# A change to a kernel

A Trainium2 kernel in raw Bass. Each change is traced through the code before it is run; then its result is given, and at the end why.

## The inputs

From the reference program:

~~~python
kernel_name = 'mk_seq_postln_d1_jaxref_r8_6d6125'
~~~

The reference program's inputs, by name, type and shape:

~~~text
L0_attn_x: float32 [16, 512, 128]
L0_attn_w_qkv: float32 [384, 128]
L0_attn_w_proj: float32 [128, 128]
L0_attn_q_norm_w: float32 [8]
L0_attn_k_norm_w: float32 [8]
L0_ffn_w_q: float32 [2048, 128]
L0_ffn_keys: float32 [8, 32, 2, 128]
L0_ffn_expert_down: float32 [1024, 128]
L0_ffn_expert_up: float32 [1024, 128]
L0_ffn_norm_w: float32 [128]
~~~

## The kernel

This version passes the check below. Parts that the changes do not touch are left out, as marked.

~~~python
import concourse.bass as bass
from concourse import mybir
from contextlib import ExitStack
from itertools import islice
class Signal:
    def __init__(self, sem, per_batch, seed=0):
        self.sem, self.per_batch, self.seed = sem, per_batch, seed
    def value(self, b, n):
        assert self.seed + n >= 1 or (isinstance(b, int) and b * self.per_batch + self.seed + n >= 1)
        return b * self.per_batch + (self.seed + n)
def attention_then_peer_layer(nc, x, w_qkv, w_proj, q_norm_w, k_norm_w, w_q, keys, expert_down, expert_up,
                              norm_w, rope_table, out):
    fp32, bf16, fp16, u16, i32 = (
        mybir.dt.float32, mybir.dt.bfloat16, mybir.dt.float16, mybir.dt.uint16, mybir.dt.int32)
    ALU, ACT, AX = mybir.AluOpType, mybir.ActivationFunctionType, mybir.AxisListType
    P = 128
    BATCH, T, D = x.shape
    NT = T // P
    NH, HD = 16, 8
    NPAIR = NH // 2
    SLOTS = 8
    SCALE = float(HD) ** -0.5
    H, NK, TOPK = keys.shape[0], keys.shape[1], 8
    NEXP = expert_down.shape[0]
    NHI = NEXP // P
    NCAND = 20
    SAFE_SCORE = 64.0
    LN_EPS, RMS_EPS = 1e-5, 1e-6
    NEG = -1e30
    KC_AT = [0, 512, 1024, 896]
    PCOLS = 1280
    UNITS = 5 * 2
    NG = NH // 4
    ctx = ExitStack()
    with ctx:
        def sb(name, shape, dt):
            return ctx.enter_context(nc.sbuf_tensor(name, shape, dt))
        def pb(name):
            return ctx.enter_context(nc.psum_tensor(name, [P, 512], fp32))
        def sem(name):
            return ctx.enter_context(nc.semaphore(name))
        ident = sb("ident", [P, P], fp32)
        ident_b = sb("ident_b", [P, P], bf16)
        causal = sb("causal", [P, P], bf16)
        cand_no = sb("cand_no", [P, NCAND, TOPK], u16)
        wqkvT = sb("wqkvT", [P, 3 * D], fp32)
        wprojT = sb("wprojT", [P, D], fp32)
        simW = sb("simW", [P, 2, H, NK], fp32)
        downT = sb("downT", [P, NEXP], fp32)
        up = sb("up", [P, NHI, D], fp32)
        normw = sb("normw", [P, 1], fp32)
        far = sb("far", [P, 1], i32)
        cosw = sb("cosw", [P, NT, 2, HD], fp32)
        sinw = sb("sinw", [P, NT, 2, HD], fp32)
        spare_out = sb("spare_out", [1, 2], fp32)
        xa = sb("xa", [P, NT, D], fp32)
        xr = sb("xr", [P, NT, D], fp32)
        xT = sb("xT", [P, T], fp32)
        qk_a = sb("qk_a", [P, 2, 2, NH, HD], fp32)
        qk_n = sb("qk_n", [P, 2, 2, NH, HD], fp32)
        qk_u = sb("qk_u", [P, 2, 2, NH, HD], fp32)
        qk_ms = sb("qk_ms", [P, 64 + NT], fp32)
        qk_rs = sb("qk_rs", [P, 64 + NT], fp32)
        qk_t = sb("qk_t", [P, 64 + NT], fp32)
        stack = sb("stack", [P, 2, 2, NH, SLOTS, HD], bf16)
        qT = sb("qT", [P, NPAIR, T], bf16)
        kT = [sb("kT_even", [P, NPAIR, T], bf16), sb("kT_odd", [P, NPAIR, T], bf16)]
        vp = sb("vp", [P, NT, NH, HD + 1], fp32)
        prob = sb("prob", [P, 4, PCOLS], fp32)
        xn = sb("xn", [P, T], fp32)
        rden = sb("rden", [P, NT, 4], fp32)
        r2 = sb("r2", [P, NT, D], fp32)
        o = r2[:, :, :].rearrange("p t (h d) -> p t h d", h=NH)
        r1 = xr
        stats = sb("stats", [P, NT, 6], fp32)
        mv = [sb("mv1", [P, NT, 2], fp32), sb("mv2", [P, NT, 2], fp32)]
        var = sb("var", [P, 2, NT], fp32)
        rs = sb("rs", [P, 2, NT], fp32)
        rs_t = sb("rs_t", [P, 2, NT], fp32)
        y_new = sb("y_new", [P, NT, D], fp32)
        y = sb("y", [P, NT, D], fp32)
        yi = sb("yi", [P, NT, D], fp32)
        oT = oTn = yi[:, :, :].rearrange("p t d -> p (t d)")
        sims = sb("sims", [P, 2, 2, H, NK], fp32)
        topv = sb("topv", [P, NT, 2, H, TOPK], fp32)
        topi = sb("topi", [P, NT, 2, H, TOPK], u16)
        i12 = sb("i12", [P, 2, H, TOPK], fp16)
        candv = sb("candv", [P, 2, H, NCAND], fp32)
        cande = sb("cande", [P, 2, H, NCAND], fp16)
        fsel = sb("fsel", [P, NT, H, TOPK], fp32)
        psel = sb("psel", [P, 2, H, TOPK], u16)
        gat = sb("gat", [P, 2, H, NCAND, TOPK], fp16)
        qk_r = gat[:, :, :, :, :].rearrange("p a h c k -> p (a h c k)").bitcast(fp32)[:, 0:512]\
            .rearrange("p (s t h d) -> p s t h d", s=2, t=2, h=NH)
        esel = sb("esel", [P, NT, H * TOPK], fp32)
        eint = sb("eint", [P, 2, P], u16)
        elo = sb("elo", [P, 2, P], u16)
        ehi = sb("ehi", [P, 2, P], u16)
        wpart = sb("wpart", [P, 3, 2, P], bf16)
        wrest = sb("wrest", [P, 2, P], fp32)
        onehot = sb("onehot", [P, P, 2, P], bf16)
        hot_hi = sb("hot_hi", [P, NHI, 2 * P], bf16)
        whot = sb("whot", [P, 3, 2, NHI, P], bf16)
        hid = sb("hid", [P, NHI, T], fp32)
        tmp = onehot[:, :, :, :].rearrange("p a b c -> p (a b c)").bitcast(fp32)
        wq_raw = tmp[:, 0:2048].rearrange("p (g d) -> p g d", g=16)
        keys_raw = tmp[:, 2048:2560].rearrange("p (c s d) -> p c s d", c=2, s=2)
        keysT = tmp[:, 2560:3072]
        wqkv_raw = tmp[:, 3072:3456].rearrange("p (g d) -> p g d", g=3)
        wproj_raw = tmp[:, 3456:3584]
        down_raw = tmp[:, 3584:4608].rearrange("p (g d) -> p g d", g=8)
        rope = tmp[:, 4608:4640].rearrange("p (t c d) -> p t c d", t=NT, c=2)
        qkw = tmp[:, 4640:4656].rearrange("p (s d) -> p s d", s=2)
        qkw_sq = tmp[:, 4656:4672].rearrange("p (s d) -> p s d", s=2)
        pair_sq = tmp[:, 4672:4680].rearrange("p (s d) -> p s d", s=2)
        score_sq = tmp[:, 4680:4684]
        most_sq = tmp[:, 4684:4685]
        peak, peak_rest = (x[:, 0:64].rearrange("p (t h) -> p t h", t=NT) for x in (qk_t, qk_ms))
        shift = qk_u[:, :, :, :, :].rearrange("p s t h d -> p (s t h d)").bitcast(bf16)\
            .rearrange("p (h c d) -> p h c d", h=NH, c=SLOTS)
        S = [pb("S0"), pb("S1")]
        OV = pb("OV")
        A = pb("A")
        F = [pb("F0"), pb("F1")]
        G = [pb("G0"), pb("G1")]
        def stacked(bank):
            return bank[:, :].bitcast(bf16).rearrange("p (j t) -> p j t", j=NPAIR)
        w_loaded, const_done, zero_done = sem("w_loaded"), sem("const_done"), sem("zero_done")
        set_tr, set_ev, set_mm, set_w = sem("set_tr"), sem("set_ev"), sem("set_mm"), sem("set_w")
        waits_passed = sem("waits_passed")
        ROOT_STEPS = 11
        def signal(name, per_batch, seed=0):
            return Signal(sem(name), per_batch, seed)
        xa_loaded = signal("xa_loaded", 16)
        xr_loaded = signal("xr_loaded", 16)
        out_stored = signal("out_stored", 16, 48)
        a_ready = signal("a_ready", 6)
        c_ready = signal("c_ready", 13)
        xT_done = signal("xT_done", 1)
        sq_done = signal("sq_done", NT)
        v_done = signal("v_done", NT)
        ms_done = signal("ms_done", 2)
        qroot = signal("qroot", 2 * (1 + ROOT_STEPS))
        qn_done = signal("qn_done", 2)
        rope_done = signal("rope_done", 8)
        rot_done = signal("rot_done", 4, 1)
        first_done = signal("first_done", 2)
        rest_done = signal("rest_done", 2)
        second_done = signal("second_done", 2)
        stack_done = signal("stack_done", 2, 1)
        qT_done = signal("qT_done", NT)
        kT_done = signal("kT_done", NT)
        s_ready = signal("s_ready", NG * UNITS)
        exp_done = signal("exp_done", NG * UNITS, 2)
        pv_done = signal("pv_done", NG, 1)
        oT_done = signal("oT_done", NG, 1)
        rden_done = signal("rden_done", NG)
        o_done = signal("o_done", NG)
        oTn_done = signal("oTn_done", 1)
        ln1 = signal("ln1", 5 + ROOT_STEPS, 5 + ROOT_STEPS)
        yi_done = signal("yi_done", 1)
        f_ready = signal("f_ready", 14)
        xn_done = signal("xn_done", 1)
        sims_done = signal("sims_done", NT, 1)
        topv_done = signal("topv_done", NT)
        top1_done = signal("top1_done", NT, 2)
        i12_done = signal("i12_done", NT)
        cand_done = signal("cand_done", NT, 1)
        fsel_done = signal("fsel_done", NT)
        top2_done = signal("top2_done", NT)
        hotc_done = signal("hotc_done", NT)
        gat_done = signal("gat_done", 2 * NT)
        esel_done = signal("esel_done", NT)
        hid_done = signal("hid_done", NHI, 2)
        dec = signal("dec", 4, 4)
        hot_done = signal("hot_done", 3)
        g_ready = signal("g_ready", 8)
        g_free = signal("g_free", 8, 2)
        ffn_ready = signal("ffn_ready", 1)
        ln2 = signal("ln2", 4, 3 * 4)
        root_alone = signal("root_alone", ROOT_STEPS)
        kept = signal("kept", 1, 1)
        out_ready = signal("out_ready", 1)
        seeded = [out_stored, sims_done, hid_done, kept, rot_done, stack_done, exp_done, pv_done, oT_done, ln1, dec, ln2, cand_done, top1_done, g_free]
        peak_ready = signal("peak_ready", NT * NH)
        peak_done = signal("peak_done", NT * NH)
        shift_steps = signal("shift_steps", 1 + 4 * NT)
        shift_turned = signal("shift_turned", NT)
        shift_added = signal("shift_added", NT)
        bound_steps = sem("bound_steps")
        A_USES = [(f"o{g}", [(o_done, g + 1)]) for g in range(NG)]
        A_USES += [("oTn", [(oTn_done, 1)]), ("proj", [(ln1, 1)])]
        C_USES = [("xT", [(xT_done, 1)])]
        C_USES += [(f"qkv{t}", [(v_done, t + 1)]) for t in range(NT)]
        for t in range(NT):
            C_USES += [(f"Q{t}", [(qT_done, t + 1)]), (f"K{t}", [(kT_done, t + 1)])]
        F_USES = [("xn", [(xn_done, 1)])]
        F_USES += [(f"sims{t}", [(sims_done, t + 1)]) for t in range(NT)]
        F_USES += [("sel", [(dec, 2)])]
        F_USES += [(f"hid{c}", [(hid_done, c + 1)]) for c in range(NHI)]
        def pass_wait(eng):
            eng.sem_inc(waits_passed, 1)
        def number(uses, use):
            return [name for name, _ in uses].index(use)
        def wait_read(eng, b, uses, i):
            for s, n in uses[i][1]:
                eng.wait_ge(s.sem, s.value(b, n - s.per_batch if i < 0 else n))
        def a_filled(b, use):
            return a_ready.value(b, number(A_USES, use) + 1)
        def wait_a_empty(eng, b, use):
            wait_read(eng, b, A_USES, number(A_USES, use) - 1)
        def bank_c(use):
            return S[number(C_USES, use) % 2]
        def c_filled(b, use):
            return c_ready.value(b, number(C_USES, use) + 1)
        def wait_c_empty(eng, b, use):
            i = number(C_USES, use) - 2
            if i < 0:
                eng.wait_ge(exp_done.sem, exp_done.value(b, 0))
            else:
                wait_read(eng, b, C_USES, i)
        def bank_f(use):
            return F[number(F_USES, use) % 2]
        def f_filled(b, use):
            return f_ready.value(b, number(F_USES, use) + 1)
        def wait_f_empty(eng, b, use):
            wait_read(eng, b, F_USES, number(F_USES, use) - 2)
        SCORES = [[(0, 0, 0)], [(0, 1, 0), (0, 3, 384)], [(0, 2, 0), (1, 2, 256)],
                  [(1, 0, 0)], [(1, 1, 0), (1, 3, 384)]]
        SIMS_UNIT = 4
        SELECTION_STEP = 34
        WEIGHT_STEPS = list(range(1, 9)) + list(range(13, 29))
# ... lines 233 to 249 left out
            def load_xa(b):
                sp.dma_start(xa[:, :, :], x[b].rearrange("(t p) d -> p t d", p=P)).then_inc(xa_loaded.sem, 16)
            def load_xr(b):
                sp.dma_start(xr[:, :, :], x[b].rearrange("(t p) d -> p t d", p=P)).then_inc(xr_loaded.sem, 16)
            def store(b):
                sp.wait_ge(out_ready.sem, out_ready.value(b, 1))
                sp.dma_start(out[b].rearrange("(t p) d -> p t d", p=P), r2[:, :, :]).then_inc(out_stored.sem, 16)
            def next_xa(b):
                sp.wait_ge(c_ready.sem, c_filled(b, "xT"))
                load_xa(b + 1)
            def next_xr(b):
                sp.wait_ge(ln1.sem, ln1.value(b, ln1.per_batch))
                load_xr(b + 1)
# ... lines 263 to 272 left out
            store(BATCH - 4)
            next_xr(BATCH - 2)
            for b in range(BATCH - 3, BATCH):
                store(b)
            sp.wait_ge(out_stored.sem, out_stored.value(BATCH - 1, 16))
        @block.gpsimd
        def _(pool):
            pool.memset(ident[:, :], 0.0).then_inc(zero_done, 1)
            pool.memset(ident_b[:, :], 0.0).then_inc(zero_done, 1)
            pool.memset(causal[:, :], 0.0).then_inc(zero_done, 1)
            pool.wait_ge(zero_done, 3)
            for m in (ident, ident_b):
                pool.affine_select(out=m[:, :], in_=m[:, :], compare_op=ALU.not_equal, fill=1.0, base=0,
                                   pattern=[[-1, P]], channel_multiplier=1).then_inc(const_done, 1)
            pool.affine_select(out=causal[:, :], in_=causal[:, :], compare_op=ALU.is_ge, fill=NEG, base=0,
                               pattern=[[1, P]], channel_multiplier=-1).then_inc(const_done, 1)
            pool.iota(cand_no[:, :, :], pattern=[[1, NCAND], [0, TOPK]], base=0, channel_multiplier=0).then_inc(const_done, 1)
            pool.wait_ge(const_done, 4)
            def rotate(b, half):
                pool.wait_ge(qn_done.sem, qn_done.value(b, half + 1))
                pool.wait_ge(stack_done.sem, stack_done.value(b, half))
                for i in range(2):
                    for dst, tab in ((qk_a, cosw), (qk_u, sinw)):
                        w = tab[:, 2 * half + i].unsqueeze(2).to_broadcast([P, 2, NH, HD])
                        pool.tensor_tensor(dst[:, :, i], qk_n[:, :, i], w, ALU.mult).then_inc(rope_done.sem, 1)
                pool.wait_ge(rope_done.sem, rope_done.value(b, 4 * half + 4))
                a, u, r = (x[:, :, :, :, :].rearrange("p s t h d -> p (s t h) d") for x in (qk_a, qk_u, qk_r))
                pool.tensor_tensor(r[:, :, 0:4], a[:, :, 0:4], u[:, :, 4:8], ALU.subtract).then_inc(rot_done.sem, 1)
                pool.tensor_tensor(r[:, :, 4:8], a[:, :, 4:8], u[:, :, 0:4], ALU.add).then_inc(rot_done.sem, 1)
            def split(b, half):
                st = stack[:, :, :, :, :, :].rearrange("p s t h c d -> p (s t h) c d")
                u, r = (x[:, :, :, :, :].rearrange("p s t h d -> p (s t h) d") for x in (qk_u, qk_r))
                pool.wait_ge(first_done.sem, first_done.value(b, half + 1))
                pool.tensor_tensor(u, r, st[:, :, 2, :], ALU.subtract).then_inc(rest_done.sem, 1)
                pool.wait_ge(second_done.sem, second_done.value(b, half + 1))
                pool.tensor_tensor(st[:, 0:32, 4, :], u[:, 0:32], st[:, 0:32, 5, :], ALU.subtract)
                pool.tensor_tensor(st[:, 32:64, 0, :], u[:, 32:64], st[:, 32:64, 5, :], ALU.subtract)\
                    .then_inc(stack_done.sem, 1)
            def candidates(b, t):
                pool.wait_ge(top1_done.sem, top1_done.value(b, t + 1))
                pool.wait_ge(cand_done.sem, cand_done.value(b, t))
                pass_wait(pool)
                for side, scale in enumerate((NK, 1)):
                    last = pool.tensor_scalar(i12[:, side], topi[:, t, side], float(scale), None, ALU.mult)
                last.then_inc(i12_done.sem, 1)
                pool.wait_ge(i12_done.sem, i12_done.value(b, t + 1))
                last = None
                for dst, one, two in ((candv, topv[:, t, 0], topv[:, t, 1]), (cande, i12[:, 0], i12[:, 1])):
                    c = dst[:, t % 2]
                    pool.tensor_tensor(c[:, :, 0:8], one[:, :, 0:1].to_broadcast([P, H, 8]), two, ALU.add)
                    pool.tensor_tensor(c[:, :, 8:12], one[:, :, 1:2].to_broadcast([P, H, 4]), two[:, :, 0:4],
                                       ALU.add)
                    pool.tensor_tensor(c[:, :, 12:16].rearrange("p h (a b) -> p h a b", a=2),
                                       one[:, :, 2:4].unsqueeze(3).to_broadcast([P, H, 2, 2]),
                                       two[:, :, 0:2].unsqueeze(2).to_broadcast([P, H, 2, 2]), ALU.add)
                    last = pool.tensor_tensor(c[:, :, 16:20], one[:, :, 4:8],
                                              two[:, :, 0:1].to_broadcast([P, H, 4]), ALU.add)
                last.then_inc(cand_done.sem, 1)
            def gather(b, t):
                pool.wait_ge(hotc_done.sem, hotc_done.value(b, t + 1))
                g = gat[:, t % 2]
                pool.tensor_tensor(g, g, cande[:, t % 2].unsqueeze(3).to_broadcast([P, H, NCAND, TOPK]), ALU.mult)\
                    .then_inc(gat_done.sem, 1)
                pool.wait_ge(gat_done.sem, gat_done.value(b, 2 * t + 1))
                pool.tensor_tensor(g[:, :, 0:10], g[:, :, 0:10], g[:, :, 10:20], ALU.add)\
                    .then_inc(gat_done.sem, 1)
            def keep_rows(b):
                pool.wait_ge(ln1.sem, ln1.value(b, ln1.per_batch))
                pool.wait_ge(ln2.sem, ln2.value(b, 1 - ln2.per_batch))
                pass_wait(pool)
                pool.tensor_copy(y[:, :, :], y_new[:, :, :]).then_inc(kept.sem, 1)
            def iteration(b, late, older, nxt):
                if late is not None:
                    candidates(late, 0)
                    candidates(late, 1)
                    gather(late, 0)
                    candidates(late, 2)
                    gather(late, 1)
                    candidates(late, 3)
                    gather(late, 2)
                    gather(late, 3)
                if nxt is not None:
                    for half in range(2):
                        rotate(nxt, half)
                        split(nxt, half)
                if late is not None:
                    keep_rows(late)
            iteration(None, None, None, 0)
            iteration(0, None, None, 1)
            iteration(1, 0, None, 2)
            with pool.Fori(2, BATCH - 1) as b:
                iteration(b, b - 1, b - 2, b + 1)
            iteration(BATCH - 1, BATCH - 2, BATCH - 3, None)
            iteration(None, BATCH - 1, BATCH - 2, None)
            iteration(None, None, BATCH - 1, None)
        @block.scalar
        def _(act):
            act.wait_ge(w_loaded, 160)
            spare_in = normw[0:1, 0:1]
            def normed(b):
                act.wait_ge(f_ready.sem, f_filled(b, "xn"))
                bank = bank_f("xn")
                act.activation(xn[:, :], bank[:, :], ACT.Copy, scale=normw[:, 0:1]).then_inc(xn_done.sem, 1)
            def similarities(b, t):
                act.wait_ge(f_ready.sem, f_filled(b, f"sims{t}"))
                act.wait_ge(top1_done.sem, top1_done.value(b, t - 1))
                bank = bank_f(f"sims{t}")
                act.activation(sims[:, t % 2].rearrange("p s h k -> p (s h k)"), bank[:, :], ACT.Copy)\
                    .then_inc(sims_done.sem, 1)
            def hidden(b, c):
                act.wait_ge(f_ready.sem, f_filled(b, f"hid{c}"))
                bank = bank_f(f"hid{c}")
                act.activation(hid[:, c, :], bank[:, :], ACT.Gelu).then_inc(hid_done.sem, 1)
            def taken_qkv(b, t):
                act.wait_ge(c_ready.sem, c_filled(b, f"qkv{t}"))
                bank = bank_c(f"qkv{t}")
                act.wait_ge(rot_done.sem, rot_done.value(b, t // 2 * 2))
                sides = bank[:, 0:2 * D].rearrange("p (s h d) -> p s h d", s=2, h=NH)
                act.activation(qk_a[:, :, t % 2], sides, ACT.Square)
                act.activation(qk_n[:, :, t % 2], sides, ACT.Copy).then_inc(sq_done.sem, 1)
                act.activation(vp[:, t, :, 0:HD], bank[:, 2 * D:3 * D].rearrange("p (h d) -> p h d", h=NH), ACT.Copy)\
                    .then_inc(v_done.sem, 1)
            def first_parts(b, half):
                st = stack[:, :, :, :, :, :].rearrange("p s t h c d -> p (s t h) c d")
                r = qk_r[:, :, :, :, :].rearrange("p s t h d -> p (s t h) d").unsqueeze(2)\
                    .to_broadcast([P, 64, 3, HD])
                act.wait_ge(rot_done.sem, rot_done.value(b, 2 * half + 2))
                act.activation(st[:, 0:32, 0:3, :], r[:, 0:32], ACT.Copy)
                act.activation(st[:, 32:64, 2:5, :], r[:, 32:64], ACT.Copy).then_inc(first_done.sem, 1)
            def second_parts(b, half):
                st = stack[:, :, :, :, :, :].rearrange("p s t h c d -> p (s t h) c d")
                u = qk_u[:, :, :, :, :].rearrange("p s t h d -> p (s t h) d").unsqueeze(2)\
                    .to_broadcast([P, 64, 2, HD])
                act.wait_ge(rest_done.sem, rest_done.value(b, half + 1))
                act.activation(st[:, 0:32, 3:6:2, :], u[:, 0:32], ACT.Copy)
                act.activation(st[:, 32:64, 1:6:4, :], u[:, 32:64], ACT.Copy).then_inc(second_done.sem, 1)
            def transposed(b, t):
                act.wait_ge(c_ready.sem, c_filled(b, f"Q{t}"))
                act.activation(qT[:, :, t * P:(t + 1) * P], stacked(bank_c(f"Q{t}")), ACT.Copy)\
                    .then_inc(qT_done.sem, 1)
                act.wait_ge(c_ready.sem, c_filled(b, f"K{t}"))
                src = stacked(bank_c(f"K{t}"))
                act.activation(kT[0][0:64, :, t * P:(t + 1) * P], src[0:64], ACT.Copy)
                act.activation(kT[1][64:128, :, t * P:(t + 1) * P], src[64:128], ACT.Copy).then_inc(kT_done.sem, 1)
            def exps(b, g, units):
                act.wait_ge(pv_done.sem, pv_done.value(b, g))
                for u in units:
                    n = g * UNITS + u
                    act.wait_ge(s_ready.sem, s_ready.value(b, n + 1))
                    h = 2 * (u // 5)
                    src = S[n % 2][:, :]
                    if u % 5 == 2:
                        dst = prob[:, h:h + 2, KC_AT[2]:KC_AT[2] + 256]
                        src = src.rearrange("p (h n) -> p h n", h=2)
                    else:
                        h, at = (h + u % 5 // 3, 0 if u % 5 in (0, 3) else 512)
                        dst = prob[:, h, at:at + 512]
                    act.activation(dst, src, ACT.Exp, scale=SCALE).then_inc(exp_done.sem, 1)
            def attended(b, g):
                act.wait_ge(pv_done.sem, pv_done.value(b, g + 1))
                if g:
                    act.wait_ge(a_ready.sem, a_filled(b, f"o{g - 1}"))
                act.activation(oT, OV[:, :], ACT.Copy).then_inc(oT_done.sem, 1)
            def iteration(b, late, older, nxt):
                for g in range(NG):
                    if b is not None:
                        exps(b, g, range(4))
                        if g:
                            attended(b, g - 1)
                        exps(b, g, range(4, SIMS_UNIT + 2))
                    if late is not None and g < 2:
                        similarities(late, 2 + g)
                    if b is not None:
                        exps(b, g, range(SIMS_UNIT + 2, UNITS))
                if b is not None:
                    attended(b, NG - 1)
                if nxt is not None:
                    act.wait_ge(c_ready.sem, c_filled(nxt, "xT"))
                    act.activation(xT[:, :], bank_c("xT")[:, :], ACT.Copy).then_inc(xT_done.sem, 1)
                    taken_qkv(nxt, 0)
                    taken_qkv(nxt, 1)
                if b is not None:
                    act.wait_ge(a_ready.sem, a_filled(b, "oTn"))
                    act.activation(oTn, A[:, :], ACT.Copy).then_inc(oTn_done.sem, 1)
                if late is not None:
                    act.activation(spare_out[:, 0:1], spare_in[:, :], ACT.Gelu)
                if nxt is not None:
                    first_parts(nxt, 0)
                    taken_qkv(nxt, 2)
                    taken_qkv(nxt, 3)
                if late is not None:
                    hidden(late, 0)
                    hidden(late, 1)
                if nxt is not None:
                    second_parts(nxt, 0)
                if late is not None:
                    for c in range(2, NHI):
                        hidden(late, c)
                if nxt is not None:
                    transposed(nxt, 0)
                    transposed(nxt, 1)
                if b is not None:
                    normed(b)
                if nxt is not None:
                    first_parts(nxt, 1)
                if b is not None:
                    similarities(b, 0)
                if nxt is not None:
                    second_parts(nxt, 1)
                if b is not None:
                    similarities(b, 1)
                if nxt is not None:
                    act.activation(spare_out[:, 1:2], spare_in[:, :], ACT.Exp)
                    transposed(nxt, 2)
                    transposed(nxt, 3)
            iteration(None, None, None, 0)
            iteration(0, None, None, 1)
            iteration(1, 0, None, 2)
            with act.Fori(2, BATCH - 1) as b:
                iteration(b, b - 1, b - 2, b + 1)
            iteration(BATCH - 1, BATCH - 2, BATCH - 3, None)
            iteration(None, BATCH - 1, BATCH - 2, None)
            iteration(None, None, BATCH - 1, None)
        @block.tensor
        def _(pe):
            pe.wait_ge(w_loaded, 160)
            pe.wait_ge(const_done, 4)
            raw = ([wqkv_raw[:, g, :] for g in range(3)] + [wproj_raw] + [down_raw[:, g, :] for g in range(8)]
                   + [keys_raw[:, c, s, :] for s in range(2) for c in range(2)])
            for bank, quad in zip((S[0], S[1], OV, A), range(4)):
                for i in range(4):
                    last = nc.tensor.transpose(bank[:, i * P:(i + 1) * P], raw[4 * quad + i], ident[:, :])
                last.then_inc(set_tr, 1)
            pe.wait_ge(set_ev, 4)
            for s in range(2):
                for h in range(H):
                    col = (s * H + h) * NK
                    last = nc.tensor.matmul(G[0][:, col:col + NK], wq_raw[:, 2 * h + s, :],
                                            keysT[:, col:col + NK], start=True, stop=True)
            last.then_inc(set_mm, 1)
            pe.wait_ge(set_w, 1)
            pe.wait_ge(bound_steps, 5)
            far_scores = pe.value_load(far[0:1, 0:1], min_val=0, max_val=1)
            def transpose_x(b):
                pe.wait_ge(xa_loaded.sem, xa_loaded.value(b, 16))
                wait_c_empty(pe, b, "xT")
                for t in range(NT):
                    last = nc.tensor.transpose(bank_c("xT")[:, t * P:(t + 1) * P], xa[:, t, :], ident[:, :])
                last.then_inc(c_ready.sem, 1)
            def project_qkv(b, t):
                if t == 0:
                    pe.wait_ge(xT_done.sem, xT_done.value(b, 1))
                wait_c_empty(pe, b, f"qkv{t}")
                nc.tensor.matmul(bank_c(f"qkv{t}")[:, 0:3 * D], xT[:, t * P:(t + 1) * P], wqkvT[:, :], start=True, stop=True)\
                    .then_inc(c_ready.sem, 1)
            def transpose_stack(b, t):
                pe.wait_ge(stack_done.sem, stack_done.value(b, t // 2 + 1))
                for side, use in enumerate("QK"):
                    wait_c_empty(pe, b, f"{use}{t}")
                    st = stack[:, side, t % 2].rearrange("p (j h) s d -> p j (h s d)", h=2)
                    for j in range(NPAIR):
                        last = nc.tensor.transpose(stacked(bank_c(f"{use}{t}"))[:, j, :], st[:, j, :], ident_b[:, :])
                    last.then_inc(c_ready.sem, 1)
            def shift_by_maxima(b):
                pe.wait_ge(kT_done.sem, kT_done.value(b, NT))
                wait_a_empty(pe, b, "o0")
                for t in range(NT):
                    keys_up_to = (t + 1) * P
                    for h in range(NH):
                        n = t * NH + h
                        if n:
                            pe.wait_ge(peak_done.sem, peak_done.value(b, n))
                        nc.tensor.matmul(A[:, 0:keys_up_to], qT[:, h // 2, t * P:keys_up_to],
                                         kT[h % 2][:, h // 2, 0:keys_up_to], start=True, stop=False,
                                         skip_group_check=True)
                        nc.tensor.matmul(A[:, t * P:keys_up_to], causal[:, :], ident_b[:, :], start=False,
                                         stop=True, skip_group_check=True).then_inc(peak_ready.sem, 1)
                pe.wait_ge(peak_done.sem, peak_done.value(b, NT * NH))
                for t in range(NT):
                    pe.wait_ge(shift_steps.sem, shift_steps.value(b, 1 + 4 * (t + 1)))
                    if t:
                        pe.wait_ge(shift_added.sem, shift_added.value(b, t))
                    st = shift.rearrange("p (j h) c d -> p j (h c d)", h=2)
                    for j in range(NPAIR):
                        last = nc.tensor.transpose(stacked(A)[:, j, :], st[:, j, :], ident_b[:, :])
                    last.then_inc(shift_turned.sem, 1)
                pe.wait_ge(shift_added.sem, shift_added.value(b, NT))
            def scores(b, g, units):
                if g == 0:
                    pe.wait_ge(kT_done.sem, kT_done.value(b, NT))
                for u in units:
                    n = g * UNITS + u
                    pe.wait_ge(exp_done.sem, exp_done.value(b, n - 1))
                    j = 2 * g + u // 5
                    bank = S[n % 2]
                    for half, kc, col in SCORES[u % 5]:
                        pe_k = kT[half][:, j, kc * P:(kc + 1) * P]
                        nc.tensor.matmul(bank[:, col:col + T - kc * P], pe_k, qT[:, j, kc * P:T],
                                         start=True, stop=False, skip_group_check=True)
                        last = nc.tensor.matmul(bank[:, col:col + P], ident_b[:, :], causal[:, :],
                                                start=False, stop=True, skip_group_check=True)
                    last.then_inc(s_ready.sem, 1)
            def attend(b, g):
                pe.wait_ge(exp_done.sem, exp_done.value(b, (g + 1) * UNITS))
                pe.wait_ge(oT_done.sem, oT_done.value(b, g))
                if g == 0:
                    pe.wait_ge(ln2.sem, ln2.value(b, 1 - 3 * ln2.per_batch))
                for kc in range(NT):
                    for i in range(4):
                        last = nc.tensor.matmul(
                            OV[32 * i:32 * i + HD + 1, kc * P:T], vp[:, kc, 4 * g + i, :],
                            prob[:, i, KC_AT[kc]:KC_AT[kc] + T - kc * P], start=(kc == 0), stop=(kc == NT - 1),
                            skip_group_check=True)
                last.then_inc(pv_done.sem, 1)
            def transpose_o(b, g):
                pe.wait_ge(oT_done.sem, oT_done.value(b, g + 1))
                wait_a_empty(pe, b, f"o{g}")
                for t in range(NT):
                    last = nc.tensor.transpose(A[:, t * P:(t + 1) * P], oT[:, t * P:(t + 1) * P], ident[:, :])
                last.then_inc(a_ready.sem, 1)
            def turn_outputs(b):
                pe.wait_ge(o_done.sem, o_done.value(b, NG))
                wait_a_empty(pe, b, "oTn")
                for t in range(NT):
                    last = nc.tensor.transpose(A[:, t * P:(t + 1) * P],
                                               o[:, t].rearrange("p h d -> p (h d)"), ident[:, :])
                last.then_inc(a_ready.sem, 1)
            def project_out(b):
                pe.wait_ge(oTn_done.sem, oTn_done.value(b, 1))
                wait_a_empty(pe, b, "proj")
                for t in range(NT):
                    last = nc.tensor.matmul(A[:, t * P:(t + 1) * P], oTn[:, t * P:(t + 1) * P], wprojT[:, :],
                                            start=True, stop=True)
                last.then_inc(a_ready.sem, 1)
            def project_similarities(b, t):
                bank = bank_f(f"sims{t}")
                wait_f_empty(pe, b, f"sims{t}")
                pe.wait_ge(xn_done.sem, xn_done.value(b, 1))
                nc.tensor.matmul(bank[:, :], xn[:, t * P:(t + 1) * P],
                                 simW[:, :, :, :].rearrange("p s h k -> p (s h k)"), start=True, stop=True)\
                    .then_inc(f_ready.sem, 1)
            def transpose_yi(b):
                bank = bank_f("xn")
                pe.wait_ge(yi_done.sem, yi_done.value(b, 1))
                wait_f_empty(pe, b, "xn")
                for t in range(NT):
                    last = nc.tensor.transpose(bank[:, t * P:(t + 1) * P], yi[:, t, :], ident[:, :])
                last.then_inc(f_ready.sem, 1)
            def hidden_products(b):
                for c in range(NHI):
                    bank = bank_f(f"hid{c}")
                    wait_f_empty(pe, b, f"hid{c}")
                    nc.tensor.matmul(bank[:, :], downT[:, c * P:(c + 1) * P], xn[:, :], start=True, stop=True)\
                        .then_inc(f_ready.sem, 1)
            def transpose_selection(b):
                bank = bank_f("sel")
                pe.wait_ge(esel_done.sem, esel_done.value(b, NT))
                wait_f_empty(pe, b, "sel")
                for pair in range(2):
                    two = slice(2 * pair, 2 * pair + 2)
                    nc.tensor.transpose(bank[:, pair * P:(pair + 1) * P],
                                        esel[:, two, :].rearrange("p t k -> p (t k)"), ident[:, :])
                    last = nc.tensor.transpose(bank[:, (2 + pair) * P:(3 + pair) * P],
                                               fsel[:, two].rearrange("p t h k -> p (t h k)"), ident[:, :])
                last.then_inc(f_ready.sem, 1)
            def weights(b, part):
                chunk, quarter = part // 4, part % 4
                pair, bank = chunk // 4, G[chunk % 2]
                if part % 16 == 0:
                    pe.wait_ge(hot_done.sem, hot_done.value(b, 2 + pair))
                if quarter == 0:
                    pe.wait_ge(g_free.sem, g_free.value(b, chunk - 1))
                for i in range(8 * quarter, 8 * quarter + 8):
                    t = chunk % 4 * 32 + i
                    for w_part in range(3):
                        last = nc.tensor.matmul(bank[:, 16 * i:16 * i + 16], onehot[:, :, pair, t],
                                                whot[:, w_part, :, :, t],
                                                start=(w_part == 0), stop=(w_part == 2))
                if quarter == 3:
                    last.then_inc(g_ready.sem, 1)
            def expert_outputs(b):
                pe.wait_ge(g_free.sem, g_free.value(b, 8))
                batches = min(3, BATCH - b) if isinstance(b, int) else 3
                pe.wait_ge(oT_done.sem, oT_done.value(b, NG * batches))
                for t in range(NT):
                    for c in range(NHI):
                        last = nc.tensor.matmul(OV[:, t * P:(t + 1) * P], hid[:, c, t * P:(t + 1) * P],
                                                up[:, c, :], start=(c == 0), stop=(c == NHI - 1))
                last.then_inc(ffn_ready.sem, 1)
            def iteration(b, late, older, nxt):
                for step in range(NG * UNITS):
                    g, u = step // UNITS, step % UNITS
                    if b is not None:
                        scores(b, g, [u])
                        if u == 1 and g:
                            attend(b, g - 1)
                    if older is not None and step in WEIGHT_STEPS:
                        weights(older, 8 + WEIGHT_STEPS.index(step))
                    if b is not None and u == UNITS - 1 and g:
                        transpose_o(b, g - 1)
                    if late is not None and u == SIMS_UNIT and g < 2:
                        project_similarities(late, 2 + g)
                    if late is not None and step == SELECTION_STEP:
                        transpose_selection(late)
                if b is not None:
                    attend(b, NG - 1)
                if nxt is not None:
                    transpose_x(nxt)
                if b is not None:
# ... lines 682 to 724 left out
        def _(dve):
# ... lines 726 to 751 left out
            dve.wait_ge(bound_steps, 4)
            dve.tensor_scalar(far[:, :], most_sq, (SAFE_SCORE / (SCALE * HD)) ** 2, None, ALU.is_gt)\
                .then_inc(bound_steps, 1)
            dve.wait_ge(bound_steps, 5)
# ... lines 756 to 766 left out
                def step(instruction):
                    instruction.then_inc(steps.sem, 1)
                    for lo in islice(los, 1):
                        one_hot(lo)
# ... lines 771 to 824 left out
            def normalise_o(b, g):
                if g == 0:
                    dve.wait_ge(out_stored.sem, out_stored.value(b, -32))
                dve.wait_ge(a_ready.sem, a_filled(b, f"o{g}"))
                heads = A[:, :].rearrange("p (t h c) -> p t h c", t=NT, h=4)
                dve.reciprocal(rden[:, :, :], heads[:, :, :, HD]).then_inc(rden_done.sem, 1)
                dve.wait_ge(rden_done.sem, rden_done.value(b, g + 1))
                dve.tensor_tensor(o[:, :, 4 * g:4 * g + 4, :], heads[:, :, :, 0:HD],
                                  rden[:, :, :].unsqueeze(3).to_broadcast([P, NT, 4, HD]), ALU.mult)\
                    .then_inc(o_done.sem, 1)
            def moments(src, i, steps, b):
                dve.wait_ge(steps.sem, steps.value(b, 1))
                for t in range(NT):
                    last = dve.bn_stats(stats[:, t, :], src[:, t, :])
                last.then_inc(steps.sem, 1)
                dve.wait_ge(steps.sem, steps.value(b, 2))
                pass_wait(dve)
                for t in range(NT):
                    last = dve.bn_aggr(mv[i][:, t, :], stats[:, t, :])
                last.then_inc(steps.sem, 1)
                dve.wait_ge(steps.sem, steps.value(b, 3))
# ... lines 846 to 860 left out
            def norm1_rows(b):
                dve.wait_ge(kept.sem, kept.value(b, 0))
                for t in range(NT):
                    last = dve.tensor_scalar(y_new[:, t, :], r1[:, t, :], mv[0][:, t, 0:1], rs[:, 0, t:t + 1],
                                             ALU.subtract, ALU.mult)
                last.then_inc(ln1.sem, 1)
            def norm2(b):
                dve.wait_ge(ffn_ready.sem, ffn_ready.value(b, 1))
                dve.wait_ge(out_stored.sem, out_stored.value(b, 0))
                dve.wait_ge(kept.sem, kept.value(b, 1))
                dve.tensor_tensor(r2[:, :, :].rearrange("p t d -> p (t d)"), OV[:, :],
                                  y[:, :, :].rearrange("p t d -> p (t d)"), ALU.add).then_inc(ln2.sem, 1)
                moments(r2, 1, ln2, b)
                dve.tensor_scalar(qk_ms[:, 64:64 + NT], mv[1][:, :, 1], LN_EPS, None, ALU.add)\
                    .then_inc(ln2.sem, 1)
            def norm2_root(b):
                dve.wait_ge(ln2.sem, ln2.value(b, 4))
                inverse_root(qk_ms[:, 64:64 + NT], qk_rs[:, 64:64 + NT], qk_t[:, 64:64 + NT], root_alone,
                             b - (BATCH - 3), 0)
            def norm2_rows(b):
                for t in range(NT):
                    last = dve.tensor_scalar(r2[:, t, :], r2[:, t, :], mv[1][:, t, 0:1],
                                             qk_rs[:, 64 + t:65 + t], ALU.subtract, ALU.mult)
                last.then_inc(out_ready.sem, 1)
# ... lines 885 to 915 left out
            def selected(b, t):
                dve.wait_ge(gat_done.sem, gat_done.value(b, 2 * t + 2))
                dve.tensor_reduce(esel[:, t, :].rearrange("p (h k) -> p h k", h=H),
                                  gat[:, t % 2, :, 0:10, :].rearrange("p h c k -> p h k c"), AX.X, ALU.add).then_inc(esel_done.sem, 1)
# ... lines 920 to 936 left out
            def one_hot(lo):
                dve.tensor_scalar(onehot[:, lo, :, :], elo[:, :, :], float(lo), None, ALU.is_equal)
            def one_hots(los):
                for lo in los:
                    one_hot(lo)
            def hi_one_hots(b):
                for hi in range(NHI):
                    last = dve.tensor_scalar(hot_hi[:, hi, :], ehi[:, :, :].rearrange("p a t -> p (a t)"),
                                             float(hi * P), None, ALU.is_equal)
                last.then_inc(hot_done.sem, 1)
            def weighted_one_hots(b, pair):
                dve.wait_ge(dec.sem, dec.value(b, 4))
                dve.wait_ge(hot_done.sem, hot_done.value(b, 1))
                if pair == 1:
                    dve.wait_ge(g_ready.sem, g_ready.value(b, 4))
                for part in range(3):
                    for i in range(2):
                        rows = slice(64 * i, 64 * i + 64)
                        w = wpart[rows, part, pair, :].unsqueeze(1).to_broadcast([64, NHI, P])
                        last = dve.tensor_tensor(whot[rows, part, i], hot_hi[rows, :, pair * P:pair * P + P], w,
                                                 ALU.mult)
                last.then_inc(hot_done.sem, 1)
            def apply_weights(b, chunk):
                if chunk == 0:
                    dve.wait_ge(hid_done.sem, hid_done.value(b, NHI))
                dve.wait_ge(g_ready.sem, g_ready.value(b, chunk + 1))
                pair, t0 = chunk // 4, chunk % 4 * 32
                h = hid[:, :, :].rearrange("p c (a s t) -> p a s c t", a=2, s=2)[:, pair, :, :, t0:t0 + 32]
                g = G[chunk % 2][:, :].rearrange("p (t s c) -> p s c t", s=2, c=NHI)
                dve.tensor_tensor(h, g, h, ALU.mult).then_inc(g_free.sem, 1)
# ... lines 967 to 1055 left out
_INS = ["L0_attn_x", "L0_attn_w_qkv", "L0_attn_w_proj", "L0_attn_q_norm_w", "L0_attn_k_norm_w", "L0_ffn_w_q",
        "L0_ffn_keys", "L0_ffn_expert_down", "L0_ffn_expert_up", "L0_ffn_norm_w"]
def rope_constants(seq_len, head_dim, theta):
    import numpy as np
    freqs = theta ** (-np.arange(0, head_dim, 2, dtype=np.float32) / head_dim)
    ang = np.arange(seq_len, dtype=np.float32)[:, None] * freqs.astype(np.float32)[None, :]
    return np.stack([np.cos(ang), np.sin(ang)], axis=1).astype(np.float32)
def kernel(**inputs):
# ... lines 1064 to 1070 left out
    args = [nc.dram_tensor(n, a.shape, mybir.dt.from_np(a.dtype), kind="ExternalInput").ap()
            for n, a in arrays.items()]
    out = nc.dram_tensor("out", inputs["L0_attn_x"].shape, mybir.dt.float32, kind="ExternalOutput").ap()
# ... lines 1074 to 1076 left out
~~~

## The check

Each version is built for the chip and then run in the instruction-level simulator with its race detector on. The run must end, and the outputs must be finite and agree with the reference within bounds. A version can fail by a data race, a semaphore race, a deadlock, NaN or inf, wrong values, a read of memory that it has not written, or a refusal by the build. The simulator fills memory that was never written with NaN and refuses most reads of bytes that still belong to an earlier tile. The race detector takes semaphore waits and drains, with what follows from them, as order. Queue order serves between TensorE's matmuls and transposes, except in the row-tile case below; on another engine it does not order a compute instruction's write after an earlier compute instruction's read, whatever the distance. It also counts as data races, when nothing orders them, two engines on one PSUM bank and 32-partition quadrant, reads included; two matmuls from different row tiles of one tiling mode into one bank and quadrant; and two Pool instructions in which different Q7 cores both read or both write the same 16 partitions, the cores being counted from each operand's start partition. A wait on an engine's compute instruction covers its earlier compute instructions. Most reads of SBUF or PSUM bytes last written under another tensor's name are refused, padding included.

## Change 1, to the kernel above

~~~diff
--- before.py
+++ after.py
@@ -470,15 +470,14 @@
                         hidden(late, c)
                 if nxt is not None:
                     transposed(nxt, 0)
+                    first_parts(nxt, 1)
                     transposed(nxt, 1)
                 if b is not None:
                     normed(b)
                 if nxt is not None:
-                    first_parts(nxt, 1)
+                    second_parts(nxt, 1)
                 if b is not None:
                     similarities(b, 0)
-                if nxt is not None:
-                    second_parts(nxt, 1)
                 if b is not None:
                     similarities(b, 1)
                 if nxt is not None:
~~~

### Trace

1. The diff, hunk by hunk, all in the ScalarE `iteration`.
 - `first_parts(nxt, 1)` moves from after `normed(b)` to between `transposed(nxt, 0)` and `transposed(nxt, 1)`. It waits on `rot_done`, reads `qk_r`, writes `stack` slots 0:3 and 2:5, and increments `first_done`.
 - `second_parts(nxt, 1)` moves ahead of `similarities(b, 0)`. It waits on `rest_done`, reads `qk_u`, writes `stack`, and increments `second_done`.
 - No shape, bank or increment count changes.

2. Who uses `stack`? It is `[P, 2, 2, NH, SLOTS, HD]`: side, t%2, head, slot, d. There is one buffer for both halves. `first_parts` flattens "(s t h)" to 64 rows: `st[:, 0:32, 0:3, :]` is side Q for both t%2 values, and `st[:, 32:64, 2:5, :]` is side K for both. The TensorE readers are the transposes in `transpose_stack(b, t)`, with `st = stack[:, side, t % 2]`. So t=0 and t=1 read half 0, while t=2 and t=3 read half 1 from the same bytes.

3. Numbers for the prologue, `iteration(None, None, None, 0)`, batch 0. C_USES are xT=0, qkv0..3=1..4, Q0=5, K0=6, Q1=7, K1=8, up to K3=12. So `c_filled` is 6 for Q0, 7 for K0, 8 for Q1 and 9 for K1. Before the change ScalarE ran `transposed(0, 1)`, which waits c_ready>=9, and only then `first_parts(0, 1)`. The wait at 9 covers the K1 transposes and every earlier TensorE instruction, so all reads of half 0 were finished before the overwrite.

4. After the change, ScalarE waits c_ready>=6 and >=7 in `transposed(0, 0)`, increments `qT_done` and `kT_done` to 1, then enters `first_parts(0, 1)`. Its one wait is `rot_done.value(b, 2 * half + 2)`, which is 0+1+4=5. The c_ready>=9 wait now comes after the writes.

5. Does rot_done>=5 carry an order after the Q1 and K1 reads? `rotate(0, 1)` on Pool waits `qn_done` value 2 and `stack_done.value(b, half)`=2. The latter is met by `split(0, 0)`, the producer of half 0, and also releases `transpose_stack(0, 0)` and `(0, 1)`, which wait for the same 2. It says nothing of TensorE reads having ended. `split(0, 0)` itself waits only for `first_done` and `second_done`, both ScalarE writes.

6. Could `qn_done` carry it? The VectorE `normalise` is partly left out and is not guessed at. Its visible input, `taken_qkv(0, 2)` and `(0, 3)`, comes from c_ready 4 and 5, before Q0. In the prologue b is None, so no printed norm1 or projection work stands between. No printed line on this path waits for c_ready 8 or 9.

7. When do the TensorE reads run? `wait_c_empty` for Q1 looks at index 5, so qT_done>=1. For K1 it looks at index 6, so kT_done>=1. That last increment sits on the final instruction of `transposed(0, 0)`, directly ahead of `first_parts(0, 1)` in the ScalarE queue. The eight K1 transposes read `stack[:, 1, 1]` from then on, while ScalarE writes `st[:, 32:64, 2:5, :]`, which includes that side and t. A semaphore releases the two streams together and none closes them. The Trainium skill's overview states that engines run in parallel and meet only through semaphores, so this is an unordered read and write of SBUF. Values would also suffer, as K1 could mix rows of t=3 with those of t=1.

8. Middle trip, b=2, nxt=3: `rot_done` target is 3*4+1+4=17, while c_ready K1 is 3*13+9=48. The same wait is missing on ScalarE. Left-out TensorE and VectorE ordering might help there, but it cannot help the prologue. The last trip that does this has nxt=BATCH-1, with the same pair.

9. Does the earlier wait deadlock? `rot_done` needs Pool and VectorE work on qkv2 and qkv3, which ScalarE has already copied. `transpose_stack(nxt, 1)` needs only transposed 0. Nothing printed makes `rotate(nxt, 1)` depend on `transposed(nxt, 1)`, so no cycle shows.

10. Second hunk: `second_parts(nxt, 1)` waits rest_done, fed by Pool `split` after `first_done`. Neither needs `similarities(b, 0)`. Both semaphores keep their counts and order, and that move closes cleanly.

11. Weighing: the moved `first_parts(nxt, 1)` overwrites `stack` with no path from the Q1/K1 transposes, already in the prologue. The forecast is a reported data race between ScalarE writes and TensorE reads of `stack`, ahead of any comparison of values.

Verdict before the run: it fails with a data race (chance of passing: 4 in 100).

### Result

The version failed with a data race.

~~~text
RaceCondition: Single-core race (core 0)
WRITE(stack) without proper synchronization with prior op READ(stack) which is PE instruction #57, but this WRITE is only synchronized with PE instructions through #56.
Prior Instruction I-1656 :  PE Matmult wait:S[qT_done]>=1 out=[dt.bfloat16@S1_set:[[1024, 128], [1, 128]]] in=[dt.bfloat16@ident_b_set:[[128, 128], [1, 128]], dt.bfloat16@stack_set+1024:[[4096, 128], [1, 128]]] start_tensor_calc=True stop_tensor_calc=True is_transpose=True tile_size=(128, 128) tile_position=(0, 0) 
Current Instruction I-649 : ACT Activation wait:S[rot_done]>=5 out=[dt.bfloat16@stack_set:[[4096, 128], [64, 32], [1, 24]]] in=[dt.float32@gat_set:[[1280, 128], [8, 32], [0, 3], [1, 8]], 0, 1, 0] func=ActivationFunctionType.Copy 
~~~

## Trying a fix

Steps 4 and 7 found it. Offset 1024 of `stack` is the Q side at t%2=1, so the read at `qT_done`>=1, PE #57, is the first Q1 transpose. The write has only `rot_done`>=5, covering PE through #56. ScalarE needs `c_ready` at K1's count, 9, before that write.

~~~diff
--- before.py
+++ after.py
@@ -398,4 +398,6 @@
                     .to_broadcast([P, 64, 3, HD])
                 act.wait_ge(rot_done.sem, rot_done.value(b, 2 * half + 2))
+                if half:
+                    act.wait_ge(c_ready.sem, c_filled(b, "K1"))
                 act.activation(st[:, 0:32, 0:3, :], r[:, 0:32], ACT.Copy)
                 act.activation(st[:, 32:64, 2:5, :], r[:, 32:64], ACT.Copy).then_inc(first_done.sem, 1)
~~~

The wait at K1's count covers all Q1 and K1 transposes, so every half 0 read precedes both ScalarE writes and the later writes of `stack`. Those transposes need only `transposed(nxt, 0)`, which stands earlier, so the wait adds no cycle. No count changes, and the later waits for 8 and 9 already hold. A left-out VectorE ordering that relied on the old place could still show a second fault, but that looks unlikely. Chance of passing: 90 in 100.

The patched version passed the check.

The run passes with both hunks in place, not tried on a chip and neither hunk tested alone. The patch cures the fault. It gives up `first_parts(nxt, 1)` running beside the Q1 and K1 transposes. "covering PE through #56" is misattributed: no printed line carries `rot_done`>=5 that far; the earlier `c_ready`>=7 wait does reach it. "need only `transposed(nxt, 0)`" is false: `transpose_stack` also waits for `stack_done`, which `split(nxt, 0)` raises without needing the new wait. That the wait adds no cycle rests also on TensorE's order in left-out lines, and the passing run bears it out.

## Why change 1 failed

Only semaphores order two engines, as the Trainium skill's overview states, and a wait covers the named engine only up to the instruction that raised the count. Before the change, the K1 wait inside `transposed(nxt, 1)` protected the shared `stack`, since it stood ahead of the write in ScalarE's queue.

On a chip. The same unordered overwrite is there. Wrong values are possible, not run.

The trace in hindsight. The forecast was right. Steps 3 to 5 and 7 decided it, and they hold. Step 7 dwelt on K1 and `st[:, 32:64, 2:5, :]`; the message reports the Q1 read and the other ScalarE write, a pair that step 5 already covered. Step 6 left `normalise` unread, and the result settles that nothing hidden ordered the prologue's pair. Whether left-out lines ordered the middle trips of the failing version, as step 8 allowed, stays open. The patched version passes with the wait placed inside `first_parts` and both moves kept. That agrees with steps 9 and 10, that the moves bring no deadlock, though no run shows the second move alone. Step 9 is false where it says that `transpose_stack(nxt, 1)` needs only transposed 0: it also waits for `stack_done`. Its conclusion stands.

To carry over. When a write to a buffer that another engine reads is moved ahead of a step in its own queue, check whether a wait inside that step was what proved the old contents read; a signal that they were produced does not prove it.
